# A change to a kernel

A Trainium2 kernel in raw Bass. Each change is traced through the code before it is run; then its result is given, and at the end why.

## The reference

~~~python
import numpy as np
import jax
import jax.numpy as jnp
def _softmax(x, axis=-1):
    return jax.nn.softmax(x, axis=axis)
def _gelu(x):
    return jax.nn.gelu(x, approximate=True)
def _silu(x):
    return jax.nn.silu(x)
def _sigmoid(x):
    return jax.nn.sigmoid(x)
def _layernorm(x, axis=-1, eps=1e-05):
    m = jnp.mean(x, axis=axis, keepdims=True)
    v = jnp.var(x, axis=axis, keepdims=True)
    return (x - m) / jnp.sqrt(v + eps)
def _scatter_add(tgt, idx, src, axis=0):
    return tgt.at[idx].add(src)
def _segment_sum(src, seg, n):
    return jax.ops.segment_sum(src, seg, n)
kernel_name = 'mk_gnn_preln_d2_gnn_r16_e65abf'
def setup_inputs(seed: int=0):
    np.random.seed(seed)
    _w = jnp.asarray
    def _rec_inputs():
        import jax
        import jax.numpy as jnp
        _gk = jax.random.key(seed)
        x = -0.000202 + 1 * jax.random.normal(jax.random.fold_in(_gk, 1), (3125, 128), jnp.float32)
        _s = jax.random.randint(jax.random.fold_in(_gk, 2), (50000,), 0, 3125, jnp.int32)
        _d = jax.random.randint(jax.random.fold_in(_gk, 3), (50000,), 0, 3125, jnp.int32)
        _loop = jnp.arange(3125, dtype=jnp.int32)
        src = jnp.concatenate([_s, _d, _loop])
        dst = jnp.concatenate([_d, _s, _loop])
        _o = jnp.argsort(dst, stable=True)
        src = src[_o]
        dst = dst[_o]
        edge_type_4 = jax.random.randint(jax.random.fold_in(_gk, 14), (103125,), 0, 4, jnp.int32)
        return (x, src, dst, edge_type_4)
    x, src, dst, edge_type_4 = _rec_inputs()
    def _L0_gnn_setup():
        import jax, jax.numpy as jnp
        import numpy as np
        N_NODES = 3125
        N_EDGES = 37500
        IN_DIM = 128
        HOP_NUM = 10
        ALPHA = 0.1
        key = jax.random.key(seed)
        k_h, k_d, k_r, k_src, k_dst = jax.random.split(key, 5)
        h = jax.random.normal(k_h, (N_NODES, IN_DIM), dtype=jnp.float32)
        d = jax.random.uniform(k_d, (N_NODES,), dtype=jnp.float32)
        layer_reg = jax.random.uniform(k_r, (HOP_NUM,), dtype=jnp.float32)
        src = jax.random.randint(k_src, (N_EDGES,), 0, N_NODES, dtype=jnp.int64)
        dst = jax.random.randint(k_dst, (N_EDGES,), 0, N_NODES, dtype=jnp.int64)
        return {'h': h, 'd': d, 'layer_reg': layer_reg, 'src': src, 'dst': dst}
    _L0_gnn_all = _L0_gnn_setup()
    _L0_gnn_in = {k: v for k, v in _L0_gnn_all.items() if k in ('layer_reg',)}
    del _L0_gnn_all
    def _L1_gnn_setup():
        import jax, jax.numpy as jnp
        import numpy as np
        N_NODES = 3125
        N_EDGES = 37500
        DIM = 128
        N_EDGE_TYPES = 4
        N_STEPS = 4
        def _gru_cell(x, h, w_ih, w_hh, b_ih, b_hh):
            gi = x @ w_ih.T + b_ih
            gh = h @ w_hh.T + b_hh
            i_r, i_z, i_n = jnp.split(gi, 3, axis=-1)
            h_r, h_z, h_n = jnp.split(gh, 3, axis=-1)
            r = jax.nn.sigmoid(i_r + h_r)
            z = jax.nn.sigmoid(i_z + h_z)
            n = jnp.tanh(i_n + r * h_n)
            return (1.0 - z) * n + z * h
        def _step(embedding, src, dst, etype, W_msg, b_msg, w_ih, w_hh, b_ih, b_hh):
            n = embedding.shape[0]
            m = (embedding @ W_msg.T + b_msg).reshape(n, N_EDGE_TYPES, DIM)
            q = m[src, etype]
            r = jax.ops.segment_sum(q, dst, num_segments=n)
            return _gru_cell(r, embedding, w_ih, w_hh, b_ih, b_hh)
        key = jax.random.key(seed)
        ks = jax.random.split(key, 9)
        bound = 1.0 / np.sqrt(DIM)
        return {'embedding': jax.random.normal(ks[0], (N_NODES, DIM), dtype=jnp.float32), 'edge_uv': jax.random.randint(ks[1], (2, N_EDGES), 0, N_NODES, dtype=jnp.int64), 'edge_type': jax.random.randint(ks[2], (N_EDGES,), 0, N_EDGE_TYPES, dtype=jnp.int64), 'W_msg': jax.random.uniform(ks[3], (DIM * N_EDGE_TYPES, DIM), jnp.float32, -bound, bound), 'b_msg': jax.random.uniform(ks[4], (DIM * N_EDGE_TYPES,), jnp.float32, -bound, bound), 'w_ih': jax.random.uniform(ks[5], (3 * DIM, DIM), jnp.float32, -bound, bound), 'w_hh': jax.random.uniform(ks[6], (3 * DIM, DIM), jnp.float32, -bound, bound), 'b_ih': jax.random.uniform(ks[7], (3 * DIM,), jnp.float32, -bound, bound), 'b_hh': jax.random.uniform(ks[8], (3 * DIM,), jnp.float32, -bound, bound)}
    _L1_gnn_all = _L1_gnn_setup()
    _L1_gnn_in = {k: v for k, v in _L1_gnn_all.items() if k in ('W_msg', 'b_msg', 'w_ih', 'w_hh', 'b_ih', 'b_hh')}
    del _L1_gnn_all
    return {'x': x, 'src': src, 'dst': dst, 'edge_type_4': edge_type_4, 'L0_gnn_layer_reg': _L0_gnn_in['layer_reg'], 'L1_gnn_W_msg': _L1_gnn_in['W_msg'], 'L1_gnn_b_msg': _L1_gnn_in['b_msg'], 'L1_gnn_w_ih': _L1_gnn_in['w_ih'], 'L1_gnn_w_hh': _L1_gnn_in['w_hh'], 'L1_gnn_b_ih': _L1_gnn_in['b_ih'], 'L1_gnn_b_hh': _L1_gnn_in['b_hh']}
def reference(x, src, dst, edge_type_4, L0_gnn_layer_reg, L1_gnn_W_msg, L1_gnn_b_msg, L1_gnn_w_ih, L1_gnn_w_hh, L1_gnn_b_ih, L1_gnn_b_hh):
    import jax
    import jax.numpy as jnp
    def _L0_gnn_ref(h, d, layer_reg, src, dst):
        import jax, jax.numpy as jnp
        import numpy as np
        N_NODES = 3125
        N_EDGES = 37500
        IN_DIM = 128
        HOP_NUM = 10
        ALPHA = 0.1
        e = d[dst] * d[src]
        feat = h
        for i in range(HOP_NUM):
            msg = feat[src] * e[:, None]
            agg = jax.ops.segment_sum(msg, dst, num_segments=N_NODES)
            feat_p = agg * (1.0 - ALPHA) + ALPHA * h
            r = layer_reg[i]
            feat = feat_p * r + (1.0 - r) * feat
        return feat
    def _L1_gnn_ref(embedding, edge_uv, edge_type, W_msg, b_msg, w_ih, w_hh, b_ih, b_hh):
        import jax, jax.numpy as jnp
        import numpy as np
        N_NODES = 3125
        N_EDGES = 37500
        DIM = 128
        N_EDGE_TYPES = 4
        N_STEPS = 4
        def _gru_cell(x, h, w_ih, w_hh, b_ih, b_hh):
            gi = x @ w_ih.T + b_ih
            gh = h @ w_hh.T + b_hh
            i_r, i_z, i_n = jnp.split(gi, 3, axis=-1)
            h_r, h_z, h_n = jnp.split(gh, 3, axis=-1)
            r = jax.nn.sigmoid(i_r + h_r)
            z = jax.nn.sigmoid(i_z + h_z)
            n = jnp.tanh(i_n + r * h_n)
            return (1.0 - z) * n + z * h
        def _step(embedding, src, dst, etype, W_msg, b_msg, w_ih, w_hh, b_ih, b_hh):
            n = embedding.shape[0]
            m = (embedding @ W_msg.T + b_msg).reshape(n, N_EDGE_TYPES, DIM)
            q = m[src, etype]
            r = jax.ops.segment_sum(q, dst, num_segments=n)
            return _gru_cell(r, embedding, w_ih, w_hh, b_ih, b_hh)
        src, dst = (edge_uv[0], edge_uv[1])
        for _ in range(N_STEPS):
            embedding = _step(embedding, src, dst, edge_type, W_msg, b_msg, w_ih, w_hh, b_ih, b_hh)
        return embedding
    edge_index = jnp.stack([src, dst])
    deg = jnp.maximum(jax.ops.segment_sum(jnp.ones(dst.shape, jnp.float32), dst, num_segments=3125), 1.0)
    deg_isqrt = deg ** (-0.5)
    h = jnp.maximum(_layernorm(x, axis=-1), 0.0)
    x = x + _L0_gnn_ref(h, deg_isqrt, L0_gnn_layer_reg, src, dst)
    h = jnp.maximum(_layernorm(x, axis=-1), 0.0)
    x = x + _L1_gnn_ref(h, edge_index, edge_type_4, L1_gnn_W_msg, L1_gnn_b_msg, L1_gnn_w_ih, L1_gnn_w_hh, L1_gnn_b_ih, L1_gnn_b_hh)
    return x
_drawn_inputs = setup_inputs
def setup_inputs(seed=0):
    import zlib
    import numpy as np
    out = dict(_drawn_inputs(seed))
    spreads = {}
    factors = {}
    for name, (base, spread) in spreads.items():
        noise = np.random.default_rng([zlib.crc32(name.encode()), seed]).standard_normal(out[name].shape)
        drawn = base * np.exp(spread * noise) if base else spread * noise
        out[name] = jnp.asarray(drawn.astype(out[name].dtype))
    for name, factor in factors.items():
        out[name] = (out[name] * factor).astype(out[name].dtype)
    return out
~~~

## The kernel

This version passes the check below. Parts that the changes do not touch are left out, as marked.

~~~python
from contextlib import ExitStack
import concourse.bass as bass
from concourse import mybir
DT = mybir.dt
F32, F16, F8, I32, U8 = DT.float32, DT.float16, DT.float8e4, DT.int32, DT.uint8
ALU = mybir.AluOpType
ACT = mybir.ActivationFunctionType
AX = mybir.AxisListType
ds = bass.ds
N = 3125
E = 103125
F = 128
TILES = 25
Q = N // TILES
CH = 125
NCH = E // CH
ROWS = 75
PER = NCH // ROWS
W = 8
QB = Q + 1
PAD = NCH + W + 7
CA = TILES * TILES
TYPES = 4
HOPS = 10
# ... lines 25 to 32 left out
MAGIC = 12582912.0
# ... lines 34 to 42 left out
LOADS = (TYPES + 1) * DIGITS
BIG = CA * 128
TILE_BYTES = TILES * 128
LO, MANY, LOWBITS = 0, QB, 0x03030303
LANES, LANE = 3, 9
KP = 228
KQ = 1024
BQ = 8
NB = 16
BLOCK_BYTES = CA * BQ
# ... lines 53 to 58 stand in the diff
    def __call__(self, ins):
        self.k += 1
        ins.then_inc(self.sem, 1)
        self.eng.wait_ge(self.sem, self.base + self.k)
    def loop(self, i, per):
        self.start, self.per = self.base + self.k, per
        self.base, self.k = self.start + i * per, 0
    def done(self, count):
        assert self.k == self.per, (self.k, self.per)
        self.base, self.k = self.start + count * self.per, 0
def build(nc, x, src, dst, edge_type, layer_reg, w_msg, b_msg, w_ih, w_hh, b_ih, b_hh, out):
    scr_mm = nc.dram_tensor("chunk_minmax", (2, NCH), F32).ap()
    scr_win = nc.dram_tensor("windows", (2, QB), I32).ap()
# ... lines 72 to 75 left out
    with ctx:
        def sb(name, shape, dt, where=None):
            return (where or ctx).enter_context(nc.sbuf_tensor(name, shape, dt))
        def sem(name):
            return ctx.enter_context(nc.semaphore(name))
        big1 = sb("big1", [128, BIG], U8)
# ... lines 82 to 100 left out
        scale = sb("scale", [128, HOPS + 1], I32)
# ... lines 102 to 128 left out
        windows = sb("windows_row", [1, 2 * QB], I32)
        flag = sb("flag", [1, 1], I32)
        both0 = sb("both0", [128, 1], F32)
        scrap = sb("scrap", [128, 1], I32)
        ones16 = sb("ones16", [128, 128], F16)
        onesf = sb("onesf", [128, 1], F32)
        hd = sb("hd", [128, TILES, F], F32)
        with ExitStack() as b:
# ... lines 137 to 145 stand in the diff
            iota_pair = sb("iota_pair", [128, KP], F16, b)
            iota_place = sb("iota_place", [128, 128, W], F16, b)
            q_off = sb("q_off", [128, QB], F32, b)
# ... lines 149 to 153 left out
        with ExitStack() as b:
# ... lines 155 to 158 left out
            emb_parts = sb("emb_parts", [128, 2, TILES, Q], F16, b)
            m_full = sb("m_full", [128, 2, 512], F32, b)
        emb = hd[:, :, 0:Q]
        sb("shared_room", [128, 27 * 1024 + 64], U8)
        with ExitStack() as b:
            big2 = sb("big2", [128, BIG], U8, b)
# ... lines 165 to 171 stand in the diff
            edge_e = sb("edge_e", [128, 2, PER * CH], F32, b)
            edge_t = sb("edge_t", [128, PER * CH], F32, b)
            mm = sb("mm", [128, 2, PER], F32, b)
            mmb = sb("mmb", [128, 2, NCH], F32, b)
            chunk = sb("chunk", [128, NCH], F32, b)
            hit = sb("hit", [128, 2, NCH], F32, b)
# ... lines 178 to 197 left out
        with ExitStack() as b:
# ... lines 199 to 201 left out
            tab_f = sb("tab_f", [128, PAD], F32, b)
# ... lines 203 to 207 left out
        ps = ctx.enter_context(nc.psum_tensor("ps", [128, 8, 512], F32))
# ... lines 209 to 214 left out
        s_key, s_tr, s_trc = sem("edge_rows_made"), sem("edge_rows_transposed"), sem("tables_made")
        s_win, s_win_out, s_win_in = sem("windows_made"), sem("windows_stored"), sem("windows_loaded")
        s_wtr, s_wout = sem("weights_transposed"), sem("weights_out")
# ... lines 218 to 224 stand in the diff
        s_iota_g = sem("general_iota_made")
        s_wst_g, s_hot_g, s_hot_used_g = sem("general_window_staged"), sem("general_onehots_made"), sem("general_onehots_used")
        s_xs_n, s_more_g, s_more_used_g = sem("general_extra_staged"), sem("general_extra_made"), sem("general_extra_used")
        s_taken_g, s_digit_g = sem("general_counts_taken"), sem("general_digit_written")
        s_flag, s_flagp, s_flagi = sem("excess_reduced"), sem("excess_summed"), sem("flag_made")
        s_packed = [sem("packed_stored_even"), sem("packed_stored_odd")]
# ... lines 231 to 252 left out
        def _(sp):
# ... lines 254 to 259 left out
            sp.dma_start(mmb[0:QB, :, :], scr_mm.partition_broadcast(QB)).then_inc(s_mm_in, 16)
            sp.wait_ge(s_win, 1)
            with nc.allow_non_contiguous_dma("126 x 2 words"):
                sp.dma_start(scr_win.rearrange("s q -> q s"), win_i[0:QB, :]).then_inc(s_win_out, 16)
            sp.wait_ge(s_win_out, 16)
            sp.dma_start(windows[0:1, :], scr_win.rearrange("(o s) q -> o (s q)", o=1)).then_inc(s_win_in, 16)
            for blk in range(NB):
                sp.wait_ge(s_bytes, 2 + blk + 1)
                sp.dma_start(packed_dram[:, blk, :], packed[:, blk % 2, :]).then_inc(s_packed[blk % 2], 16)
            sp.wait_ge(s_flagi, 1)
            over_any = sp.value_load(flag[0:1, 0:1], min_val=0, max_val=1)
            sp.wait_ge(s_packed[0], 16 + 8 * NB)
            sp.wait_ge(s_packed[1], 16 + 8 * NB)
            sp.dma_start(x_again[0:Q, :, :].rearrange("p c f -> p (c f)"), x_v).then_inc(s_xa, 16)
            with sp.If(over_any < 1):
                for k in range(BLOCKS):
                    sp.wait_ge(s_acc, (HOPS - 1) * TILES + START[k] + SIZES[k])
                    a, z = START[k] * TILE_BYTES, (START[k] + SIZES[k]) * TILE_BYTES
                    sp.dma_start(big1[:, a:z].rearrange("p (b n) -> p b n", b=NB),
                                 packed_dram[:, :, START[k] * TILES * BQ:(START[k] + SIZES[k]) * TILES * BQ]).then_inc(s_pblk[k], 16)
# ... lines 280 to 293 left out
        def _(pool):
            pool.memset(ident[:, :], 0.0).then_inc(s_const, 1)
            pool.wait_ge(s_const, 1)
            pool.affine_select(out=ident[:, :], in_=ident[:, :], compare_op=ALU.not_equal, fill=1.0, base=0,
                               pattern=[[-1, 128]], channel_multiplier=1).then_inc(s_const, 1)
            pool.iota(chunk[:, :], [[1, NCH]], base=0, channel_multiplier=0,
                      allow_small_or_imprecise_dtypes=True).then_inc(s_const, 1)
            pool.iota(q25[:, :], [[TILES - 1, 2]], base=0, channel_multiplier=TILES,
                      allow_small_or_imprecise_dtypes=True).then_inc(s_const, 1)
            pool.iota(iota_pair[:, :], [[1, KP]], base=0, channel_multiplier=0,
                      allow_small_or_imprecise_dtypes=True).then_inc(s_const, 1)
            pool.iota(iota_place[:, :, :], [[1, 128], [0, W]], base=0, channel_multiplier=0,
                      allow_small_or_imprecise_dtypes=True).then_inc(s_const, 1)
            pool.iota(q_off[:, :], [[KQ, QB]], base=0, channel_multiplier=0,
                      allow_small_or_imprecise_dtypes=True).then_inc(s_const, 1)
# ... lines 309 to 314 left out
            def stage(n, q, b, hot, staged):
                lo = pool.value_load(windows[0:1, ds(q, 1)], min_val=0, max_val=NCH)
                pool.wait_ge(hot, W * n + W)
# ... lines 318 to 327 stand in the diff
            pool.wait_ge(s_flagi, 1)
            over_any = pool.value_load(flag[0:1, 0:1], min_val=0, max_val=1)
            with pool.If(over_any < 1):
                share_largest()
            with pool.If(over_any > 0):
                pool.wait_ge(s_tables, 1)
                pool.iota(iota_pair_g[:, :], [[1, CA + 1]], base=0, channel_multiplier=0,
                          allow_small_or_imprecise_dtypes=True).then_inc(s_iota_g, 1)
                with pool.Fori(0, LOADS) as load:
                    with pool.Fori(0, QB // 2) as i:
                        for b in range(2):
                            stage(QB * load + 2 * i + b, 2 * i + b, b, s_hot_g, s_wst_g)
                    pool.wait_ge(s_digit_g, QB * load + QB + 2)
                    pool.dma_start(digits_dram[ds(load, 1), :, :].rearrange("o p n -> (o p) n"), big1[:, :]).then_inc(s_plane, 16)
                pool.wait_ge(s_plane, 16 * LOADS)
                with pool.Fori(0, HOPS + 1) as u:
                    with pool.Fori(0, TILES) as c:
# ... lines 345 to 358 left out
        def _(act):
# ... lines 360 to 374 left out
            act.activation(wt_g[:, 4 * F:6 * F], ps[:, 5, 0:2 * F], ACT.Copy).then_inc(s_wout, 1)
# ... lines 376 to 379 left out
            act.sem_inc(s_taken, BANKS)
            act.sem_inc(s_bytes, 2)
            act.sem_inc(s_packed[0], 16)
            act.sem_inc(s_packed[1], 16)
            act.sem_inc(s_taken_g, 2)
            act.sem_inc(s_rl, 1)
            act.sem_inc(s_sig, 1)
# ... lines 387 to 390 left out
            def summed(q, register, more_used):
                act.reg_add(register, register, act.value_load(windows[0:1, ds(q + MANY, 1)], min_val=0, max_val=NCH))
# ... lines 393 to 422 stand in the diff
                act.activation(hd[0:Q, c, :], hd[0:Q, c, :], ACT.Relu, bias=to_hd[0:Q, 1, c:c + 1]).then_inc(s_hd, 1)
            act.wait_ge(s_flagi, 1)
            over_any = act.value_load(flag[0:1, 0:1], min_val=0, max_val=1)
            with act.If(over_any > 0):
                act.wait_ge(s_tables, 1)
                with act.Fori(0, LOADS) as load:
                    with act.Fori(0, QB // 2) as i:
                        for b in range(2):
                            n = QB * load + 2 * i + b
                            act.wait_ge(s_hot_used_g, W * n + 2 * W)
                            summed(2 * i + b, extras_g, s_more_used_g)
                            act.wait_ge(s_digit_g, n + 1)
                            act.activation(cnt_i[:, b, :], pairs[b], ACT.Copy).then_inc(s_taken_g, 1)
# ... lines 436 to 438 left out
            for c in range(TILES):
                act.activation(parts0[0:Q, c, 0, :], hd[0:Q, c, :], ACT.Copy, scale=to_hd[0:Q, 1, c:c + 1]).then_inc(s_high0, 1)
            root(3)
            for k in range(BLOCKS):
                act.wait_ge(s_ntr, k + 1)
                act.activation(emb_parts[:, 0, START[k]:START[k] + SIZES[k], :],
                               ps[:, k, 0:SIZES[k] * Q].rearrange("p (c q) -> p c q", q=Q), ACT.Relu, scale=EMB).then_inc(s_eh, 1)
                act.activation(emb[:, START[k]:START[k] + SIZES[k], :],
                               ps[:, k, 0:SIZES[k] * Q].rearrange("p (c q) -> p c q", q=Q), ACT.Relu).then_inc(s_emb, 1)
            def high(s, first, last):
                for a in range(first, last):
                    act.wait_ge(s_mfull, TILES * s + a + 2)
                    act.activation(m_parts[0:Q, a, 0, :], m_full[0:Q, a % 2, :], ACT.Copy).then_inc(s_hi, 1)
            def emb_high(first, n):
                act.activation(emb_parts[:, 0, ds(first, n), :], emb[:, ds(first, n), :], ACT.Copy, scale=EMB).then_inc(s_eh, 1)
            def update(turn, n, bank, meanwhile=None):
                act.activation(r_parts[:, bank, 0, 0:n], ps[:, bank, 0:n], ACT.Copy, scale=r_out).then_inc(s_rt, 1)
                if meanwhile:
                    meanwhile()
                act.wait_ge(s_grz, turn + 1)
                act.activation(gate_r[:, 0:n], ps[:, 2, 0:n], ACT.Sigmoid, bias=bias_rz[:, 0:1], scale=g_scale[:, 1:2]).then_inc(s_sig, 1)
                act.activation(gate_z[:, 0:n], ps[:, 3, 0:n], ACT.Sigmoid, bias=bias_rz[:, 1:2], scale=g_scale[:, 1:2]).then_inc(s_sig, 1)
                act.wait_ge(s_ct, turn + 2)
                act.activation(cand[:, 0:n], gate_r[:, 0:n], ACT.Tanh, bias=bias_ih[:, 2:3], scale=g_scale[:, 1:2]).then_inc(s_tanh, 1)
# ... lines 463 to 488 left out
        def _(pe):
# ... lines 490 to 498 left out
            for j in range(3):
# ... lines 500 to 502 left out
                for k in range(PER):
                    col = k % 6 * ROWS
                    last = pe.transpose(ps[0:CH, j % 2 * 2 + k // 6, col:col + ROWS],
                                        edge_p[0:ROWS, j, k * CH:(k + 1) * CH], ident[0:ROWS, 0:ROWS])
# ... lines 507 to 509 left out
            pe.wait_ge(s_wout, 1)
            extras = pe.alloc_register("extras_seen")
# ... lines 512 to 525 stand in the diff
                        pe.reg_add(extras, extras, 1)
                        pe.wait_ge(s_more, pe.snap(extras))
                        pe.matmul(ps[:, j, 0:KP], hot_place_x[0:CH, :], hot_pair_x[0:CH, :],
                                  start=False, stop=False, skip_group_check=True).then_inc(s_more_used, 1)
            def count_general(n, q, b):
# ... lines 531 to 533 left out
                for w in range(W):
                    pe.wait_ge(s_hot_g, W * n + w + 2 * W + 1)
# ... lines 536 to 541 left out
                with pe.If(many > 0):
                    with pe.Fori(0, many):
                        pe.reg_add(extras_g, extras_g, 1)
                        pe.wait_ge(s_more_g, pe.snap(extras_g))
                        pe.matmul(first, hot_place_x[0:CH, :], hot_pair_g[0:CH, W, 0:512 - PS0],
                                  start=False, stop=False, skip_group_check=True)
                        pe.matmul(second, hot_place_x[0:CH, :], hot_pair_g[0:CH, W, 512 - PS0:CA],
# ... lines 549 to 557 stand in the diff
                    last = pe.matmul(ps[:, 6, c:c + 1], tot_f8[0:Q, c, a, :], ones16[0:Q, 0:1],
                                     start=a == 0, stop=a == TILES - 1, skip_group_check=True)
            last.then_inc(s_deg, 1)
# ... lines 561 to 564 left out
            def tile_sum(turn, rhs, bank):
                pe.wait_ge(s_epi, turn + 1)
                wait_alone(s_ld, 16 * DIGITS * (turn + 1))
# ... lines 568 to 572 left out
            with pe.If(over_any > 0):
# ... lines 574 to 577 left out
                pe.sem_inc(s_sacc, 1)
                pe.sem_inc(s_sacc_m, 1)
# ... lines 580 to 622 left out
            def gates(turn, n, bank, e):
                pe.wait_ge(s_rl, turn + 2)
                pe.wait_ge(s_sig, 2 * turn + 1)
                pe.wait_ge(s_ct, turn + 1)
# ... lines 627 to 638 left out
            with pe.If(over_any > 0):
                with pe.Fori(0, STEPS) as s:
# ... lines 641 to 644 left out
                    with pe.Fori(0, TILES) as c:
                        turn = TILES * s + c
                        pe.wait_ge(s_rl, turn + 1)
                        wait_alone(s_ld_m, 16 * TYPES * DIGITS * (turn + 1))
# ... lines 649 to 657 left out
                        pe.wait_ge(s_epi_m, turn + 1)
# ... lines 659 to 713 left out
        def _(dve):
            steps, steps_g = Chain(dve, s_dve), Chain(dve, s_dve_g)
            def step(ins):
                steps(ins)
            TS, STT, TT = dve.tensor_scalar, dve.scalar_tensor_tensor, dve.tensor_tensor
# ... lines 719 to 723 left out
            def one_over_root(to, n):
                dve.wait_ge(s_sqr, n)
                step(dve.reciprocal(rs[0:Q, 2, :], rs[0:Q, 1, :]))
                step(TT(rs[0:Q, 3, :], rs[0:Q, 2, :], rs[0:Q, 2, :], ALU.mult))
                step(TT(rs[0:Q, 3, :], rs[0:Q, 3, :], rs[0:Q, 0, :], ALU.mult))
                step(TS(rs[0:Q, 3, :], rs[0:Q, 3, :], -0.5, 1.5, ALU.mult, ALU.add))
                step(TT(to, rs[0:Q, 3, :], rs[0:Q, 2, :], ALU.mult))
            def magnitude(ap, of, by):
                step(TS(ap, of, by, None, ALU.mult))
                step(STT(out=ap, in0=ap, scalar=-1.0, in1=ap, op0=ALU.mult, op1=ALU.max))
            dve.memset(keys[:, :], -1e6)
            step(dve.memset(tab[:, :, :], 0.0))
            target, source, kind = (edge_i[0:ROWS, j, :] for j in range(3))
            key, place, weight = (edge_p[0:ROWS, j, :] for j in range(3))
            by_chunk = target.rearrange("p (k e) -> p k e", k=PER)
            dve.wait_ge(s_edges[0], 16)
# ... lines 740 to 754 left out
            STT(out=key, in0=within, scalar=float(TILES), in1=key, op0=ALU.mult, op1=ALU.add).then_inc(s_key, 2)
# ... lines 756 to 782 left out
            dve.tensor_copy(win_i[0:QB, 1:2], lohi[0:QB, 2:3]).then_inc(s_win, 1)
# ... lines 784 to 790 left out
            step(STT(out=mbound[:, 0:4], in0=mbound[:, 0:4], scalar=BOUND * 1.001, in1=bias_nat[:, :],
                     op0=ALU.mult, op1=ALU.add))
            dve.tensor_reduce(mbound[:, 5:6], mbound[:, 0:4], AX.X, ALU.max).then_inc(s_bnd, 1)
# ... lines 794 to 800 stand in the diff
            made = dve.alloc_register("extras_made")
            dve.reg_mov(made, 0)
# ... lines 803 to 806 left out
            dve.sem_inc(s_more_used, 1)
            dve.sem_inc(s_more_used_g, 1)
            dve.sem_inc(s_mfull, 1)
            dve.sem_inc(s_mp, 1)
            dve.sem_inc(s_ct, 1)
# ... lines 812 to 823 stand in the diff
                        dve.reg_add(made, made, 1)
                        dve.wait_ge(s_more_used, dve.snap(made))
                        col = nc.s_assert_within(lo + j + W, 0, PAD - 1)
                        TS(win_x[0:CH, 0:1], keys[0:CH, ds(col, 1)], q_off[0:CH, ds(q, 1)], None, ALU.subtract)
                        dve.tensor_copy(win_x[0:CH, 1:3], tab[0:CH, :, ds(col, 1)].rearrange("p j o -> p (j o)"))\
                           .then_inc(s_xs, 1)
                        dve.wait_ge(s_xs, dve.snap(made))
                        TS(hot_place_x[0:CH, :], iota_place[0:CH, :, 0], win_x[0:CH, 1:2], None, ALU.is_equal)
                        TS(hot_pair_x[0:CH, :], iota_pair[0:CH, :], win_x[0:CH, 0:1], win_x[0:CH, 2:3],
# ... lines 833 to 847 stand in the diff
                dve.wait_ge(s_wst_g, n + 1)
                weights = win[0:CH, b, 1, :]
                steps_g(TS(weights, weights, want[0:CH, ds(m, 1)], every[0:CH, ds(m, 1)], ALU.is_equal, ALU.max))
                dve.wait_ge(s_hot_used_g, W * n + 1)
                TT(hot_place[0:CH, b, :, :], iota_place[0:CH, :, :],
                   win_p[0:CH, b:b + 1, :].broadcast_to([CH, 128, W]), ALU.is_equal)
                for w in range(W):
                    dve.wait_ge(s_hot_used_g, W * n + w + 1)
                    TS(hot_pair_g[0:CH, w, :], iota_pair_g[0:CH, :], win[0:CH, b, 0, w:w + 1],
                       win[0:CH, b, 1, w:w + 1], ALU.is_equal, ALU.mult).then_inc(s_hot_g, 1)
                with dve.If(many > 0):
                    lo = dve.value_load(windows[0:1, ds(q, 1)], min_val=0, max_val=NCH - 1)
                    with dve.Fori(0, many) as j:
# ... lines 861 to 864 left out
                        dve.tensor_copy(win_x[0:CH, 1:3], tab[0:CH, :, ds(col, 1)].rearrange("p j o -> p (j o)"))\
                           .then_inc(s_xs_n, 1)
                        dve.wait_ge(s_xs_n, dve.snap(made_g))
                        TS(win_x[0:CH, 2:3], win_x[0:CH, 2:3], want[0:CH, ds(m, 1)], every[0:CH, ds(m, 1)],
                           ALU.is_equal, ALU.max).then_inc(s_xs_g, 1)
                        dve.wait_ge(s_xs_g, dve.snap(made_g))
# ... lines 871 to 891 stand in the diff
                last = dve.bn_stats(stat_x[0:Q, c, :], hd[0:Q, c, :])
            step(last)
# ... lines 894 to 931 left out
            over_any = dve.value_load(flag[0:1, 0:1], min_val=0, max_val=1)
            with dve.If(over_any > 0):
                dve.wait_ge(s_packed[0], 16 + 8 * NB)
                dve.wait_ge(s_packed[1], 16 + 8 * NB)
                step_g, width = steps_g, slice(0, CH)
                step_g(dve.tensor_copy(tab_f[width, :], tab[width, 1, :]))
                step_g(TS(tab_e[width, 0, :], tab_f[width, :].bitcast(I32), 23, None, ALU.logical_shift_right))
                step_g(TS(tab_e[width, 0, :], tab_e[width, 0, :], -float(BASE_EXPONENT), 0.0, ALU.add, ALU.max))
                step_g(TS(tab_e[width, 1, :], tab_e[width, 0, :], 3, None, ALU.logical_shift_right))
                step_g(STT(out=keys[width, :], in0=tab_e[width, 1, :], scalar=float(LANE * TILES), in1=keys[width, :],
                           op0=ALU.mult, op1=ALU.add))
                step_g(TS(tab_e[width, 0, :], tab_e[width, 0, :], 7, None, ALU.bitwise_and))
                step_g(TS(tab_e[width, 0, :], tab_e[width, 0, :], 127.0, None, ALU.add))
                step_g(TS(tab_e[width, 0, :], tab_e[width, 0, :], 23, None, ALU.logical_shift_left))
                step_g(TS(tab[width, 1, :], tab_e[width, 0, :].bitcast(F32), float(ONE), None, ALU.add))
                for m in range(TYPES + 1):
                    dve.memset(want[:, m:m + 1], ONE + 4.0 ** m)
                    dve.memset(every[:, m:m + 1], float(m == TYPES))
                for d in range(DIGITS):
                    last = dve.memset(mask[:, d:d + 1], 15 << 4 * d)
                steps_g(last)
                dve.sem_inc(s_tables, 1)
                dve.wait_ge(s_iota_g, 1)
                dve.sem_inc(s_epi, 1)
                dve.sem_inc(s_epi_m, 1)
                def digit(n, q, b, d):
                    dve.wait_ge(s_taken_g, n + 3)
                    steps_g(TS(cnt_m[:, :], cnt_i[:, b, :], mask[:, ds(d, 1)], None, ALU.bitwise_and))
                    wait_carrier()
                    steps_g(TS(cnt_8[:, :], cnt_m[:, :], 1.0 / UNIT, None, ALU.mult, saturate=False))
                    steps_g(dve.tensor_copy(big1[:, :].rearrange("p (n q) -> p n q", q=128)[:, :, ds(q, 1)]
                                            .rearrange("p n q -> p (n q)"), cnt_8[:, :].bitcast(U8)))
                    dve.sem_inc(s_digit_g, 1)
# ... lines 965 to 979 left out
                with dve.Fori(0, TILES) as c:
# ... lines 981 to 983 left out
                    dve.sem_inc(s_epi, 1)
# ... lines 985 to 992 left out
            dve.sem_inc(s_tohd, 1)
            def split(step, value, c, parts, power, rest=None):
                at = parts[0:Q, c, :, :] if isinstance(c, int) else parts[0:Q, ds(c, 1), :, :].rearrange("p c h f -> p (c h) f")
# ... lines 996 to 1059 left out
            def unpack(s, k, t):
# ... lines 1061 to 1066 left out
                TS(slots[:, t % 2, 0:n * 4].bitcast(I32).rearrange("p (n b w) -> p n b w", b=NB, w=2),
                   big1[:, first:first + n * 4].bitcast(I32).rearrange("p (b n w) -> p n b w", b=NB, w=2),
                   2 * t, LOWBITS, ALU.logical_shift_right, ALU.bitwise_and).then_inc(s_slot, 1)
            dve.sem_inc(s_slot_free, 2)
            dve.sem_inc(s_ring, RING)
            for c in range(TILES):
                dve.wait_ge(s_high0, c + 1)
                STT(out=parts0[0:Q, c, 1, :], in0=hd[0:Q, c, :], scalar=to_hd[0:Q, 1, c:c + 1], in1=parts0[0:Q, c, 0, :],
                    op0=ALU.mult, op1=ALU.subtract).then_inc(s_parts, 1)
# ... lines 1076 to 1081 left out
            dve.wait_ge(s_packed[0], 16 + 8 * NB)
            dve.wait_ge(s_packed[1], 16 + 8 * NB)
            with dve.If(over_any > 0):
                with dve.Fori(0, HOPS // 2) as i:
                    steps_g.loop(i, 2 * (1 + 6 * TILES))
                    outer = steps_g.base
                    for par, parts in enumerate((parts1, parts0)):
# ... lines 1089 to 1091 left out
                        with dve.Fori(0, TILES) as c:
# ... lines 1093 to 1095 left out
                            dve.sem_inc(s_epi, 1)
# ... lines 1097 to 1103 left out
            with dve.If(over_any < 1):
                def hop(h, par, before):
                    step(TS(coef[0:Q, :], inv_deg[0:Q, :], gain[0:Q, ds(h, 1)], None, ALU.mult))
                    for c in range(TILES):
                        dve.wait_ge(s_acc, before + c + 1)
                        hop_tile(step, ps[0:Q, (par * TILES + c) % RING, :], c, h, (parts1, parts0)[par],
                                 lambda: dve.sem_inc(s_ring, 1)).then_inc(s_parts, 1)
# ... lines 1111 to 1118 left out
                for c in range(TILES):
                    dve.wait_ge(s_acc, TILES * (HOPS - 1) + c + 1)
                    new_features(step, ps[0:Q, (TILES + c) % RING, :], c)
                    dve.sem_inc(s_ring, 1)
# ... lines 1123 to 1128 left out
            dve.sem_inc(s_x2, 1)
            steps = Chain(dve, s_dve_late)
            rsqrt(stats[0:Q, :, 1], EPS, dis[0:Q, :], 3)
            for c in range(TILES):
                TS(normed[0:Q, c, :], x2[0:Q, c, :], stats[0:Q, c, 0:1], dis[0:Q, c:c + 1],
                   ALU.subtract, ALU.mult).then_inc(s_nrm, 1)
            dve.wait_ge(s_x2_out, 16)
            def low(s, a):
                dve.wait_ge(s_hi, TILES * s + a + 1)
                TT(m_parts[0:Q, a, 1, :], m_full[0:Q, a % 2, :], m_parts[0:Q, a, 0, :], ALU.subtract).then_inc(s_mp, 1)
# ... lines 1139 to 1149 left out
            def low_sums(turn, n, bank):
                dve.wait_ge(s_rt, turn + 1)
                STT(out=r_parts[:, bank, 1, 0:n], in0=ps[:, bank, 0:n], scalar=r_out, in1=r_parts[:, bank, 0, 0:n],
                    op0=ALU.mult, op1=ALU.subtract).then_inc(s_rl, 1)
            def update(step, turn, n, e, wide, meanwhile=None):
                dve.wait_ge(s_gn, turn + 1)
                dve.wait_ge(s_sig, 2 * turn + 2)
                step(STT(out=gate_r[:, 0:n], in0=ps[:, 5, 0:n], scalar=bias_hn, in1=gate_r[:, 0:n],
                         op0=ALU.add, op1=ALU.mult))
                TT(gate_r[:, 0:n], ps[:, 4, 0:n], gate_r[:, 0:n], ALU.add).then_inc(s_ct, 1)
                if meanwhile:
                    meanwhile()
                dve.wait_ge(s_tanh, turn + 1)
                step(TT(wide(gate_r), e, wide(cand), ALU.subtract))
                dve.wait_ge(s_sig, 2 * turn + 3)
                step(TT(gate_r[:, 0:n], gate_r[:, 0:n], gate_z[:, 0:n], ALU.mult))
                step(TT(e, wide(cand), wide(gate_r), ALU.add))
            def emb_low(first, n):
                STT(out=emb_parts[:, 1, ds(first, n), :], in0=emb[:, ds(first, n), :], scalar=EMB,
                    in1=emb_parts[:, 0, ds(first, n), :], op0=ALU.mult, op1=ALU.subtract).then_inc(s_el, 1)
# ... lines 1170 to 1172 left out
            with dve.If(over_any > 0):
                steps_g.base, steps_g.k = steps_g.base + steps_g.k, 0
                start = steps_g.base
                with dve.Fori(0, STEPS) as s:
                    messages(s, 0, TILES)
                    with dve.Fori(0, TILES) as c:
# ... lines 1179 to 1183 left out
                        dve.sem_inc(s_epi_m, 1)
                        dve.wait_ge(s_eh, BLOCKS + TILES * s + c + 1)
                        emb_low(c, 1)
            with dve.If(over_any < 1):
# ... lines 1188 to 1190 left out
                with dve.Fori(0, STEPS) as s:
# ... lines 1192 to 1199 left out
                    for k in range(BLOCKS):
# ... lines 1201 to 1216 left out
                        dve.sem_inc(s_emb, 1)
# ... lines 1218 to 1250 left out
~~~

## The check

Each version is built for the chip and then run in the instruction-level simulator with its race detector on. The run must end, and the outputs must be finite and agree with the reference within bounds. A version can fail by a data race, a semaphore race, a deadlock, NaN or inf, wrong values, a read of memory that it has not written, or a refusal by the build. The simulator fills memory that was never written with NaN and refuses most reads of bytes that still belong to an earlier tile.

## Change 1, to the kernel above

~~~diff
--- before.py
+++ after.py
@@ -53,6 +53,9 @@
 BASE_EXPONENT = 117
 TWOS, NIBBLES = 0x33333333, 0x0f0f0f0f
 BANKS = 8
+DEPTH = 4
+WA = 6
+WD = W - WA
 class Chain:
     def __init__(self, eng, sem):
         self.eng, self.sem, self.base, self.k = eng, sem, 0, 0
@@ -137,9 +140,11 @@
             keys = sb("keys", [128, PAD], F32, b)
             tab = sb("tab", [128, 2, PAD], F16, b)
             win = sb("win", [128, 2, 2, W], F32, b)
+            win_key = sb("win_key", [128, DEPTH, W], F16, b)
+            win_pw = sb("win_pw", [128, DEPTH, 2, W], F16, b)
+            win_w = sb("win_w", [128, DEPTH, W], F32, b)
             win_p = sb("win_p", [128, 2, W], F16, b)
             win_x = sb("win_x", [128, 3], F32, b)
-            hot_pair = sb("hot_pair", [128, 2, W, KP], F16, b)
             hot_pair_x = sb("hot_pair_x", [128, KP], F16, b)
             hot_place = sb("hot_place", [128, 2, 128, W], F16, b)
             hot_place_x = sb("hot_place_x", [128, 128], F16, b)
@@ -165,7 +170,12 @@
         with ExitStack() as b:
             words = sb("words", [128, 2, KP, BQ], I32, b)
             packed = sb("packed", [128, 2, BLOCK_BYTES], U8, b)
-            dig = sb("dig", [128, 3, BLOCK_BYTES // 4], I32, b)
+            dig = sb("dig", [128, 2, BLOCK_BYTES // 4], I32, b)
+            hot_pair = sb("hot_pair", [128, DEPTH, W, KP], F16, b)
+            marks = sb("marks", [128, DEPTH, 128, WA], F16, b)
+            weighed = sb("weighed", [128, DEPTH, WA, 128], F16, b)
+            marks_d = sb("marks_d", [128, DEPTH, 128, WD], F16, b)
+            weighed_d = sb("weighed_d", [128, DEPTH, 128, WD], F16, b)
         with ExitStack() as b:
             edge_i = sb("edge_i", [128, 3, PER * CH], I32, b)
             edge_p = sb("edge_p", [128, 3, PER * CH], F32, b)
@@ -218,7 +228,9 @@
         s_bnd, s_bndr = sem("message_bound_made"), sem("message_bound_shared")
         s_sq, s_sqr = sem("variance_made"), sem("root_made")
         s_prep = sem("staging_free")
-        s_wst, s_hot, s_hot_used = sem("window_staged"), sem("onehots_made"), sem("onehots_used")
+        s_wst, s_pairs, s_hot_used = sem("window_staged"), sem("pair_onehots_made"), sem("onehots_used")
+        s_marks, s_weighed = sem("place_onehots_made"), sem("place_onehots_weighed")
+        s_marks_d, s_weighed_d = sem("last_places_made"), sem("last_places_weighed")
         s_xs_g = sem("extra_weighed")
         s_xs, s_more, s_more_used = sem("extra_staged"), sem("extra_made"), sem("extra_used")
         s_taken, s_bytes, s_digits = sem("counts_taken"), sem("lanes_parted"), sem("digits_summed")
@@ -318,10 +330,18 @@
                 pool.tensor_tensor(win[0:CH, b, 0, :], keys[0:CH, ds(lo, W)], q_off[0:CH, ds(q, 1)].broadcast_to([CH, W]), ALU.subtract)
                 pool.tensor_copy(win[0:CH, b, 1, :], tab[0:CH, 1, ds(lo, W)])
                 pool.tensor_copy(win_p[0:CH, b, :], tab[0:CH, 0, ds(lo, W)]).then_inc(staged, 1)
-            with pool.Fori(0, Q // 2) as i:
-                stage(2 * i, 2 * i, 0, s_hot, s_wst)
-                stage(2 * i + 1, 2 * i + 1, 1, s_hot, s_wst)
-            stage(Q - 1, Q - 1, 0, s_hot, s_wst)
+            def stage_window(q, b):
+                lo = pool.value_load(windows[0:1, ds(q, 1)], min_val=0, max_val=NCH)
+                pool.wait_ge(s_hot_used, q + 1)
+                pool.tensor_copy(win_pw[0:CH, b, :, :], tab[0:CH, :, ds(lo, W)])
+                pool.tensor_copy(win_w[0:CH, b, :], tab[0:CH, 1, ds(lo, W)])
+                pool.tensor_tensor(win_key[0:CH, b, :], keys[0:CH, ds(lo, W)], q_off[0:CH, ds(q, 1)].broadcast_to([CH, W]),
+                                   ALU.subtract).then_inc(s_wst, 1)
+            with pool.Fori(0, Q // DEPTH) as i:
+                for j in range(DEPTH):
+                    stage_window(DEPTH * i + j, j)
+            for q in range(Q // DEPTH * DEPTH, Q):
+                stage_window(q, q % DEPTH)
             def share_largest():
                 pool.wait_ge(s_dm, 1)
                 pool.partition_all_reduce(w_all, w_max[:, :], 128, bass.bass_isa.ReduceOp.max).then_inc(s_dmr, 1)
@@ -393,30 +413,48 @@
                 act.wait_ge(more_used, act.snap(register))
             def evacuate(blk, b, j):
                 q = BQ * blk + j
-                act.wait_ge(s_hot_used, W * q + 3 * W)
+                act.wait_ge(s_hot_used, q + 1 + DEPTH)
                 summed(q, extras, s_more_used)
+                if j == 0:
+                    act.wait_ge(s_bytes, blk + 1)
                 act.activation(words[:, b, :, j], ps[:, j, 0:KP], ACT.Copy, scale=float(ONE)).then_inc(s_taken, 1)
-            def part_lanes(blk, turn, b, last):
-                act.wait_ge(s_taken, last + 1 + BANKS)
-                act.wait_ge(s_digits, blk + 1)
-                act.wait_ge(s_packed[b], 16 * turn + 16)
+            def part_lane(turn, b, l, last):
+                blk = 2 * turn + b
+                if l == 0:
+                    act.wait_ge(s_taken, last + 1 + BANKS)
+                    act.wait_ge(s_digits, blk + 1)
+                    act.wait_ge(s_packed[b], 16 * turn + 16)
                 lanes = words[:, b, :, :].bitcast(U8).rearrange("p n (q l) -> p (n q) l", l=4)
-                for l in range(LANES):
-                    n = min(LANE, TILES - l * LANE) * TILES * BQ
-                    at = l * LANE * TILES * BQ
-                    ins = act.activation(packed[:, b, at:at + n], lanes[:, 0:n, l], ACT.Copy)
-                ins.then_inc(s_bytes, 1)
-            def block_of(turn, b, n):
+                n = min(LANE, TILES - l * LANE) * TILES * BQ
+                at = l * LANE * TILES * BQ
+                ins = act.activation(packed[:, b, at:at + n], lanes[:, 0:n, l], ACT.Copy)
+                if l == LANES - 1:
+                    ins.then_inc(s_bytes, 1)
+            def weigh(q, b):
+                act.wait_ge(s_marks, q + 1)
+                for w in range(WA):
+                    act.activation(weighed[0:CH, b, w, :], marks[0:CH, b, :, w], ACT.Copy,
+                                   scale=win_w[0:CH, b, w:w + 1]).then_inc(s_weighed, 1)
+            def block_of(turn, b, n, turn_before):
                 blk = 2 * turn + b
-                act.wait_ge(s_bytes, blk + 1)
                 for j in range(n):
-                    evacuate(blk, b, j)
-                part_lanes(blk, turn, b, BQ * blk + n - 1)
+                    weigh(BQ * blk + j, j % DEPTH)
+                    if j >= 2:
+                        evacuate(blk, b, j - 2)
+                    elif turn_before is not None:
+                        evacuate(2 * turn_before + 1 - b, 1 - b, BQ - 2 + j)
+                    if 3 <= j < 3 + LANES and turn_before is not None:
+                        part_lane(turn_before, 1 - b, j - 3, 16 * turn_before + BQ * (1 - b) + BQ - 1)
+            block_of(0, 0, BQ, None)
             with act.Fori(0, NB // 2 - 1) as i:
-                block_of(i, 0, BQ)
-                block_of(i, 1, BQ)
-            block_of(NB // 2 - 1, 0, BQ)
-            block_of(NB // 2 - 1, 1, Q - (NB - 1) * BQ)
+                block_of(i, 1, BQ, i)
+                block_of(i + 1, 0, BQ, i)
+            block_of(NB // 2 - 1, 1, Q - (NB - 1) * BQ, NB // 2 - 1)
+            evacuate(NB - 1, 1, 3)
+            part_lane(NB // 2 - 1, 0, 2, BQ * (NB - 1) - 1)
+            evacuate(NB - 1, 1, 4)
+            for l in range(LANES):
+                part_lane(NB // 2 - 1, 1, l, Q - 1)
             root(1)
             act.wait_ge(s_mean, 1)
             for c in range(TILES):
@@ -512,14 +550,20 @@
             pe.reg_mov(extras, 0)
             extras_g = pe.alloc_register("general_extras_seen")
             pe.reg_mov(extras_g, 0)
-            pe.sem_inc(s_hot_used, 2 * W)
+            pe.sem_inc(s_hot_used, DEPTH)
             pe.sem_inc(s_hot_used_g, W)
             def count(q, b, j):
                 pe.wait_ge(s_taken, q + 1)
+                pe.wait_ge(s_pairs, q + 1)
                 for w in range(W):
-                    pe.wait_ge(s_hot, W * q + w + 2 * W + 1)
-                    pe.matmul(ps[:, j, 0:KP], hot_place[0:CH, b, :, w], hot_pair[0:CH, b, w, :],
-                              start=w == 0, stop=w == W - 1, skip_group_check=True).then_inc(s_hot_used, 1)
+                    if w < WA:
+                        pe.wait_ge(s_weighed, WA * q + w + 1)
+                    elif w == WA:
+                        pe.wait_ge(s_weighed_d, q + 1)
+                    place = weighed[0:CH, b, w, :] if w < WA else weighed_d[0:CH, b, :, w - WA]
+                    last = pe.matmul(ps[:, j, 0:KP], place, hot_pair[0:CH, b, w, :],
+                                     start=w == 0, stop=w == W - 1, skip_group_check=True)
+                last.then_inc(s_hot_used, 1)
                 many = pe.value_load(windows[0:1, ds(q + MANY, 1)], min_val=0, max_val=NCH)
                 with pe.If(many > 0):
                     with pe.Fori(0, many):
@@ -549,9 +593,9 @@
                                   start=False, stop=False, skip_group_check=True).then_inc(s_more_used_g, 1)
             with pe.Fori(0, NB - 1) as i:
                 for j in range(BQ):
-                    count(BQ * i + j, j % 2, j)
+                    count(BQ * i + j, j % DEPTH, j)
             for j in range(Q - (NB - 1) * BQ):
-                count(BQ * (NB - 1) + j, j % 2, j)
+                count(BQ * (NB - 1) + j, j % DEPTH, j)
             pe.wait_ge(s_digits, NB + 2)
             for c in range(TILES):
                 for a in range(TILES):
@@ -794,7 +838,6 @@
             dve.wait_ge(s_wtr, 1)
             dve.sem_inc(s_prep, 1)
             dve.sem_inc(s_digits, 2)
-            dve.sem_inc(s_hot, 2 * W)
             dve.sem_inc(s_hot_g, 2 * W)
             dve.sem_inc(s_digit_g, 2)
             dve.wait_ge(s_win_in, 16)
@@ -812,12 +855,17 @@
             def onehots(q, b):
                 many = dve.value_load(windows[0:1, ds(q + MANY, 1)], min_val=0, max_val=NCH)
                 dve.wait_ge(s_wst, q + 1)
-                dve.wait_ge(s_hot_used, W * q + W)
-                TT(hot_place[0:CH, b, :, :], iota_place[0:CH, :, :],
-                   win_p[0:CH, b:b + 1, :].broadcast_to([CH, 128, W]), ALU.is_equal)
-                for w in range(W):
-                    TS(hot_pair[0:CH, b, w, :], iota_pair[0:CH, :], win[0:CH, b, 0, w:w + 1],
-                       win[0:CH, b, 1, w:w + 1], ALU.is_equal, ALU.mult).then_inc(s_hot, 1)
+                dve.wait_ge(s_hot_used, q + 1)
+                TT(marks[0:CH, b, :, :], iota_place[0:CH, :, 0:WA],
+                   win_pw[0:CH, b, 0:1, 0:WA].broadcast_to([CH, 128, WA]), ALU.is_equal).then_inc(s_marks, 1)
+                TT(marks_d[0:CH, b, :, :], iota_place[0:CH, :, WA:W],
+                   win_pw[0:CH, b, 0:1, WA:W].broadcast_to([CH, 128, WD]), ALU.is_equal).then_inc(s_marks_d, 1)
+                TT(hot_pair[0:CH, b, :, :], iota_pair[0:CH, :].rearrange("p (o n) -> p o n", o=1).broadcast_to([CH, W, KP]),
+                   win_key[0:CH, b, :].rearrange("p (w o) -> p w o", o=1).broadcast_to([CH, W, KP]),
+                   ALU.is_equal).then_inc(s_pairs, 1)
+                dve.wait_ge(s_marks_d, q + 1)
+                TT(weighed_d[0:CH, b, :, :], marks_d[0:CH, b, :, :],
+                   win_pw[0:CH, b, 1:2, WA:W].broadcast_to([CH, 128, WD]), ALU.mult).then_inc(s_weighed_d, 1)
                 with dve.If(many > 0):
                     lo = dve.value_load(windows[0:1, ds(q, 1)], min_val=0, max_val=NCH - 1)
                     with dve.Fori(0, many) as j:
@@ -833,15 +881,14 @@
                            ALU.is_equal, ALU.mult).then_inc(s_more, 1)
             def sum_digits(blk, b):
                 dve.wait_ge(s_bytes, blk + 3)
-                x, low, high, lower = packed[:, b, :].bitcast(I32), dig[:, 0, :], dig[:, 1, :], dig[:, 2, :]
-                u16 = [d.bitcast(DT.uint16) for d in (low, high, lower)]
+                x, low, high = packed[:, b, :].bitcast(I32), dig[:, 0, :], dig[:, 1, :]
+                low16, high16 = low.bitcast(DT.uint16), high.bitcast(DT.uint16)
                 TS(low, x, TWOS, None, ALU.bitwise_and)
                 step(TS(high, x, 2, TWOS, ALU.logical_shift_right, ALU.bitwise_and))
-                step(TT(u16[0], u16[0], u16[1], ALU.add))
-                TS(high, low, NIBBLES, None, ALU.bitwise_and)
-                step(TS(lower, low, 4, NIBBLES, ALU.logical_shift_right, ALU.bitwise_and))
-                step(TT(big1[:, :].bitcast(DT.uint16).rearrange("p (n q) -> p n q", q=64)[:, :, ds(4 * blk, 4)],
-                        u16[1].rearrange("p (n q) -> p n q", q=4), u16[2].rearrange("p (n q) -> p n q", q=4), ALU.add))
+                step(TT(low16, low16, high16, ALU.add))
+                step(TS(high16, low16, 1.0 + 1.0 / 16, None, ALU.mult))
+                step(TS(big1[:, :].bitcast(I32).rearrange("p (n q) -> p n q", q=32)[:, :, ds(2 * blk, 2)],
+                        high.rearrange("p (n q) -> p n q", q=2), NIBBLES, None, ALU.bitwise_and))
                 dve.sem_inc(s_digits, 1)
             def onehots_general(n, q, b, m):
                 many = dve.value_load(windows[0:1, ds(q + MANY, 1)], min_val=0, max_val=NCH)
@@ -871,21 +918,19 @@
                         TS(hot_place_x[0:CH, :], iota_place[0:CH, :, 0], win_x[0:CH, 1:2], None, ALU.is_equal)
                         TS(hot_pair_g[0:CH, W, :], iota_pair_g[0:CH, :], win_x[0:CH, 0:1], win_x[0:CH, 2:3],
                            ALU.is_equal, ALU.mult).then_inc(s_more_g, 1)
-            HEAD = BQ // 2
-            for j in range(HEAD):
-                onehots(j, j % 2)
+            for j in range(BQ):
+                onehots(j, j % DEPTH)
             with dve.Fori(0, NB // 2 - 1) as i:
                 steps.loop(i, 8)
                 for b in range(2):
                     for j in range(BQ):
-                        onehots(2 * BQ * i + BQ * b + HEAD + j, j % 2)
-                    sum_digits(2 * i + b, b)
+                        onehots(2 * BQ * i + BQ * (b + 1) + j, j % DEPTH)
+                        if j == BQ - 2:
+                            sum_digits(2 * i + b, b)
             steps.done(NB // 2 - 1)
-            for j in range(BQ):
-                onehots(BQ * (NB - 2) + HEAD + j, j % 2)
+            for q in range(BQ * (NB - 1), Q):
+                onehots(q, q % DEPTH)
             sum_digits(NB - 2, 0)
-            for q in range(BQ * (NB - 1) + HEAD, Q):
-                onehots(q, q % 2)
             dve.wait_ge(s_wout, 1)
             dve.wait_ge(s_x, 16)
             for c in range(TILES):
~~~

### Trace

**1. Hunks in order.**
- Constants DEPTH=4, WA=6, WD=2.
- The first SBUF group gains `win_key`, `win_pw`, `win_w` and loses `hot_pair`.
- The `words` group gains `hot_pair` at depth 4, `marks`, `weighed`, `marks_d`, `weighed_d`; `dig` shrinks to two planes.
- `s_hot` becomes `s_pairs`; four semaphores are new.
- Pool gets `stage_window`.
- ACT gets `weigh`, later evacuation and split lane parting.
- PE `count` uses weighed places and one `s_hot_used` per q.
- DVE drops its `s_hot` increment; `onehots` and `sum_digits` are rewritten and the loops shifted.

**2. Space.** The `words` group: 14592 (words) + 10000 (packed) + 10000 (dig) + 14592 (hot_pair) + 6144 + 6144 + 2048 + 2048 = 65568 bytes. `big2` is 625\*128 = 80000 in a sibling stack, and the printed edge group alone is 66088. No peak growth. The first group loses 7296 and gains 320.

**3. Aliasing.** The new buffers reach into bytes of `mmb`, `chunk` and `hit`. Could ACT write `weighed` while these are read? DVE reads them before `s_win`, and ACT writes only after `s_marks`, behind those reads. DVE writes `marks` only after `s_hot_used` reaches 1, which PE supplies after `wait_ge(s_wout, 1)`; that PE's edge transposes are complete by then rests on waits in lines left out. Other members of these stacks are left out.

**4. Pool inputs.** `stage` used to wait on `s_hot`, seeded by DVE; now the wait is on `s_hot_used`, seeded by PE. Who orders `keys` and `tab` before the first read? PE seeds after its wait on `s_wout`, which stands after the edge transposes in its program and waits for ACT's weight evacuation. The table copies and lines 309 to 314 are left out. `windows` must already have been awaited separately, since the DVE seed stood before its own `s_win_in` wait. Nothing printed breaks this order.

**5. Slots.** `s_hot_used` starts at 4 and is 4+k after k counts. `stage_window(q)` waits for q+1, so count q-4 is done. q=0..3 go at once; q=4 needs 5, count 0 done; q=124 needs 125, count 120 done. Count q-4 itself waited for `s_pairs`, six `s_weighed` and `s_weighed_d`, so every reader of `win_key`, `win_pw`, `win_w` in that slot is finished. The same wait guards `marks`, `hot_pair`, `weighed_d`; ACT gets it through `s_marks`. Pool covers 31\*4=124 windows, then q=124 in slot 0. Blocks hold 8, so j % 4 equals q % 4.

**6. Three Pool instructions, one increment.** `s_wst` is on the last. The Trainium skill's GPSIMD engine page warns that cores run apart; but each core finishes its own earlier share first, and completion joins all eight. The three write different buffers and read only `tab`, `keys` and `q_off`, which none of them writes, so none reads another core's output.

**7. PE operands.** w<6: `s_weighed` ≥ 6q+w+1, matching six increments per `weigh`. w=6: `s_weighed_d` ≥ q+1. Final `s_weighed` is 750. Places are [125,128], pairs [125,228], both fp16. Start at w=0, stop at w=7, one bank j; reuse waits `s_taken` ≥ q+1 with seed 8, so q-8 is evacuated.

**8. ACT order.** Block 0: weigh 0..7, evacuate 0..5. `block_of(i,1,BQ,i)` evacuates 6 and 7 of block 2i, then its own 0..5; `block_of(i+1,0,BQ,i)` does the same for 2i+1. The register sum therefore rises in q order. The last call has five items: evacuations 118, 119, 120, 121, 122, lanes 0 and 1 of block 14; afterwards 123, lane 2, 124, then block 15. All 125 are covered. Evacuation wait q+5 means count q is done. `words[b]` reuse waits `s_bytes` ≥ blk+1 with seed 2: block blk-2 is parted.

**9. Deadlock?** `sum_digits(blk)` follows onehots 8(blk+1)+6. It waits `s_bytes` ≥ blk+3, given after weigh 8(blk+1)+5 and evacuation 8(blk+1)+3. Those marks are already issued. `part_lane` needs `s_digits` ≥ blk+1, i.e. block blk-2 summed, two blocks earlier on DVE. For block 14, DVE has issued everything through 124 first. Extras need count q, whose weights ACT makes before evacuating q-2. No cycle. Block 15's sum sits in unseen lines; PE still waits for NB+2.

**10. Chain.** Each `sum_digits` has four steps, two per trip, 8; `steps.loop(i, 8)` agrees. `onehots` prints none.

**11. Digits.** After masking, each nibble is at most 6. A 16-bit v is at most 0x6666 = 26214; v\*1.0625 is at most 27853, exact in fp32. The fraction is a0/16 ≤ 0.375, so rounding and truncation both give v + (v>>4). Nibble sums are at most 12, no carry. Masking with 0x0f0f0f0f gives a0+a1 and a2+a3, as before. The int32 view has 625 groups of 32 words, `ds(2*blk, 2)`, the same bytes as four 16-bit words.

**12. DVE shapes.** Pairs: [125,8,228] from broadcast [125,1,228] and [125,8,1]. `marks`: [125,128,6]. `weighed_d` waits for `s_marks_d`, closing the same-engine hazard the Trainium skill's VectorE page describes. ACT's scale is the fp32 `win_w`. Weights are fp16 values from `tab`, so times 0 or 1 is exact.

**13. `win_key` in fp16.** In-block differences 0..227 are exact, and neighbours differ by about 1024, so no false match. But padded columns 825 and up hold -1e6. For q=124 a start near 818 makes the window reach column 825, and -1e6-126976 exceeds fp16's range: -inf, or a clamp. Either compares unequal, giving 0, and weight 0 multiplies it. Outputs stay finite. Whether an intermediate infinity itself stops the run is not settled by printed text; the Trainium skill does not say how this store rounds.

**14. Weighing.** Synchronisation, counts, shapes and arithmetic close. The riskiest new access is Pool's overwrite of a four-deep window slot, closed by `pool.wait_ge(s_hot_used, q + 1)`. The remaining exposure is the fp16 overflow of the padding key, which would be met as inf on the way; second is the unseen table ordering. The forecast is a pass, with modest confidence.

Verdict before the run: it passes the check (chance of passing: 60 in 100).

### Result

The version produced NaN or inf.

~~~text
NonfiniteError: win_key has 28500 nonfinite elements, 12.5%
~~~

## Trying a fix

Step 13 found it: 28500 is 125 × 228, one of eight `win_key` columns in the broadcast read, hence 12.5%. The padding key leaves fp16's range. `win_key` must hold that difference finitely; float32 does, as `win` did, without altering the shared padding key.

~~~diff
--- before.py
+++ after.py
@@ -141,5 +141,5 @@
             tab = sb("tab", [128, 2, PAD], F16, b)
             win = sb("win", [128, 2, 2, W], F32, b)
-            win_key = sb("win_key", [128, DEPTH, W], F16, b)
+            win_key = sb("win_key", [128, DEPTH, W], F32, b)
             win_pw = sb("win_pw", [128, DEPTH, 2, W], F16, b)
             win_w = sb("win_w", [128, DEPTH, W], F32, b)
~~~

The padded column becomes about -1.127 million, finite and equal to no `iota_pair` entry; real differences stay exact. The buffer grows by 64 bytes per partition in a group that lost far more. `iota_pair` stays float16, so the comparison mixes input types, as printed `STT` lines already do. The slot waits are unchanged. What remains is a fault that the stop hid, such as the unseen table ordering or a later digit sum. Chance of passing: 82 in 100.

The patched version passed the check.

The run confirms that a float32 `win_key` removes the nonfinite values and that nothing behind them fails this check; the patched version was not run on a chip. The patch cures the fault: the padding difference is now held as a finite number. It gives up the 16-bit key buffer, for 64 bytes more per partition, and adds no wait. No other printed place needs mending.

## Why change 1 failed

A store's dtype has to hold every value that reaches it, sentinels included. fp16 ends at 65504. Before the change the same difference went to `win`, which is F32, so -1e6 from `dve.memset(keys[:, :], -1e6)` stayed finite there. By the code, `ALU.is_equal` against 0..227 gives 0 for -inf or a clamped value alike, so a chip should be unharmed; the check objects to the stored value.

The trace in hindsight. Step 13 reached the exact bytes, "-1e6-126976 exceeds fp16's range: -inf, or a clamp", then took comfort in "Outputs stay finite". The check counts NaN or inf on the way too, so finite outputs do not settle it. The step left the matter as unknown, and step 14 still forecast a pass.

The printed code gave the warning. 1e6 alone exceeds 65504, whatever q is, and the chunk count 825 and W=8 put column 825 in any window starting at 818 or later. The DVE instruction then reads that column through `win_key[0:CH, b, :]`. The copies that fill the real columns of `keys` are left out, so that column 825 keeps its -1e6 is read from the memset and the chunk count; the message's one column in eight agrees with it.

The recounted numbers of steps 2, 7 and 11 hold: 65568 and 66088 bytes, 750 weighings, and the digit bound.

To carry over. When a subtraction's output moves from fp32 to fp16, bound it for the sentinel or padding values as well as the real ones, and treat an infinite intermediate as a failure of this check even if a later comparison would turn it into 0.
